# Row-maximum search of the attention phase: diagonal score blocks of several row blocks batched into full-bank chunks, with the chunk list, slot plan and the PE and DVE search steps adapted

A Trainium2 kernel in raw Bass, reviewed for correctness before it was run.

## The reference

~~~python
import numpy as np
import jax
import jax.numpy as jnp
def _softmax(x, axis=-1):
    return jax.nn.softmax(x, axis=axis)
def _gelu(x):
    return jax.nn.gelu(x, approximate=True)
def _silu(x):
    return jax.nn.silu(x)
def _sigmoid(x):
    return jax.nn.sigmoid(x)
def _layernorm(x, axis=-1, eps=1e-05):
    m = jnp.mean(x, axis=axis, keepdims=True)
    v = jnp.var(x, axis=axis, keepdims=True)
    return (x - m) / jnp.sqrt(v + eps)
def _scatter_add(tgt, idx, src, axis=0):
    return tgt.at[idx].add(src)
def _segment_sum(src, seg, n):
    return jax.ops.segment_sum(src, seg, n)
kernel_name = 'mk_prb_d1_jaxref_r4_e6b66f'
def setup_inputs(seed: int=0):
    np.random.seed(seed)
    _w = jnp.asarray
    def _L0_attn_setup():
        import jax, jax.numpy as jnp
        import numpy as np
        N_HEAD = 16
        R = 8
        THRESHOLD = 0.1
        def _causal_attention(Q, K, V):
            D = Q.shape[-1]
            scores = jnp.einsum('bhqd,bhkd->bhqk', Q, K) / jnp.sqrt(jnp.asarray(D, Q.dtype))
            T = Q.shape[2]
            causal = jnp.tril(jnp.ones((T, T), dtype=bool))
            scores = jnp.where(causal, scores, jnp.asarray(-jnp.inf, scores.dtype))
            probs = jax.nn.softmax(scores, axis=-1)
            return jnp.einsum('bhqk,bhkd->bhqd', probs, V)
        key = jax.random.key(seed)
        k1, k2, k3 = jax.random.split(key, 3)
        B, T, C = (2, 512, 512)
        fused_dim = 3 * C
        x = jax.random.normal(k1, (B, T, C), dtype=jnp.float32)
        W_attn = jax.random.normal(k2, (fused_dim, C), dtype=jnp.float32) * (1.0 / np.sqrt(C))
        W_proj = jax.random.normal(k3, (C, C), dtype=jnp.float32) * (1.0 / np.sqrt(C))
        w_std = jnp.ones((N_HEAD,), dtype=jnp.float32) * 0.5
        w_rec = jnp.ones((N_HEAD,), dtype=jnp.float32) * 0.3
        return {'x': x, 'W_attn': W_attn, 'W_proj': W_proj, 'w_std': w_std, 'w_rec': w_rec}
    _L0_attn_in = _L0_attn_setup()
    def _L0_ffn_setup():
        import jax, jax.numpy as jnp
        import numpy as np
        B, S, H, I = (1, 64, 512, 1536)
        def _quantized_matmul(x, w, scale):
            wq = w.astype(jnp.float8_e4m3fn).astype(x.dtype)
            y = jnp.einsum('bsi,io->bso', x, wq)
            return y * scale
        key = jax.random.key(seed)
        ks = jax.random.split(key, 7)
        return {'x': jax.random.normal(ks[0], (B, S, H), dtype=jnp.float32), 'gate_w': jax.random.normal(ks[1], (H, I), dtype=jnp.float32) * 0.02, 'up_w': jax.random.normal(ks[2], (H, I), dtype=jnp.float32) * 0.02, 'down_w': jax.random.normal(ks[3], (I, H), dtype=jnp.float32) * 0.02, 'gate_scale': jax.random.uniform(ks[4], (I,), dtype=jnp.float32, minval=0.5, maxval=1.5), 'up_scale': jax.random.uniform(ks[5], (I,), dtype=jnp.float32, minval=0.5, maxval=1.5), 'down_scale': jax.random.uniform(ks[6], (H,), dtype=jnp.float32, minval=0.5, maxval=1.5)}
    _L0_ffn_in = _L0_ffn_setup()
    _d = {'L0_attn_x': _L0_attn_in['x'], 'L0_attn_W_attn': _L0_attn_in['W_attn'], 'L0_attn_W_proj': _L0_attn_in['W_proj'], 'L0_attn_w_std': _L0_attn_in['w_std'], 'L0_attn_w_rec': _L0_attn_in['w_rec'], 'L0_ffn_gate_w': _L0_ffn_in['gate_w'], 'L0_ffn_up_w': _L0_ffn_in['up_w'], 'L0_ffn_down_w': _L0_ffn_in['down_w'], 'L0_ffn_gate_scale': _L0_ffn_in['gate_scale'], 'L0_ffn_up_scale': _L0_ffn_in['up_scale'], 'L0_ffn_down_scale': _L0_ffn_in['down_scale']}
    _x0 = _d['L0_attn_x']
    _d['L0_attn_x'] = jax.random.normal(jax.random.fold_in(jax.random.key(seed), 1), (1, 4096, 512), dtype=_x0.dtype)
    del _x0
    return _d
def reference(L0_attn_x, L0_attn_W_attn, L0_attn_W_proj, L0_attn_w_std, L0_attn_w_rec, L0_ffn_gate_w, L0_ffn_up_w, L0_ffn_down_w, L0_ffn_gate_scale, L0_ffn_up_scale, L0_ffn_down_scale):
    def _L0_attn_ref(x, W_attn, W_proj, w_std, w_rec):
        import jax, jax.numpy as jnp
        import numpy as np
        N_HEAD = 16
        R = 8
        THRESHOLD = 0.1
        def _causal_attention(Q, K, V):
            D = Q.shape[-1]
            scores = jnp.einsum('bhqd,bhkd->bhqk', Q, K) / jnp.sqrt(jnp.asarray(D, Q.dtype))
            T = Q.shape[2]
            causal = jnp.tril(jnp.ones((T, T), dtype=bool))
            scores = jnp.where(causal, scores, jnp.asarray(-jnp.inf, scores.dtype))
            probs = jax.nn.softmax(scores, axis=-1)
            return jnp.einsum('bhqk,bhkd->bhqd', probs, V)
        B, T, C = x.shape
        H = N_HEAD
        head_dim = C // H
        D_std = head_dim - R
        q_std_end = H * D_std
        k_std_end = q_std_end + H * D_std
        v_end = k_std_end + C
        q_low_end = v_end + H * R
        fused = jnp.einsum('btc,fc->btf', x, W_attn)
        def split_heads(a, d):
            return a.reshape(B, T, H, d).transpose(0, 2, 1, 3)
        Q_std = split_heads(fused[..., :q_std_end], D_std)
        K_std = split_heads(fused[..., q_std_end:k_std_end], D_std)
        V = split_heads(fused[..., k_std_end:v_end], head_dim)
        Q_low = split_heads(fused[..., v_end:q_low_end], R)
        K_low = split_heads(fused[..., q_low_end:], R)
        use_ra = (w_rec > THRESHOLD).reshape(1, H, 1, 1)
        ws = jnp.sqrt(jnp.clip(w_std, 1e-08, None)).reshape(1, H, 1, 1)
        wr = jnp.sqrt(jnp.clip(w_rec, 1e-08, None)).reshape(1, H, 1, 1)
        Qf_low = jnp.where(use_ra, wr * K_low, ws * Q_low)
        Kf_low = jnp.where(use_ra, wr * Q_low, ws * K_low)
        Qf = jnp.concatenate([ws * Q_std, Qf_low], axis=-1)
        Kf = jnp.concatenate([ws * K_std, Kf_low], axis=-1)
        out = _causal_attention(Qf, Kf, V)
        out = out.transpose(0, 2, 1, 3).reshape(B, T, C)
        return jnp.einsum('btc,oc->bto', out, W_proj)
    def _L0_ffn_ref(x, gate_w, up_w, down_w, gate_scale, up_scale, down_scale):
        import jax, jax.numpy as jnp
        import numpy as np
        B, S, H, I = (1, 64, 512, 1536)
        def _quantized_matmul(x, w, scale):
            wq = w.astype(jnp.float8_e4m3fn).astype(x.dtype)
            y = jnp.einsum('bsi,io->bso', x, wq)
            return y * scale
        gate = jax.nn.silu(_quantized_matmul(x, gate_w, gate_scale))
        up = _quantized_matmul(x, up_w, up_scale)
        fuse = gate * up
        return _quantized_matmul(fuse, down_w, down_scale)
    x = L0_attn_x
    xn = _layernorm(x, axis=-1)
    x = x + _L0_attn_ref(xn, L0_attn_W_attn, L0_attn_W_proj, L0_attn_w_std, L0_attn_w_rec) + _L0_ffn_ref(xn, L0_ffn_gate_w, L0_ffn_up_w, L0_ffn_down_w, L0_ffn_gate_scale, L0_ffn_up_scale, L0_ffn_down_scale)
    return x
_drawn_inputs = setup_inputs
def setup_inputs(seed=0):
    import zlib
    import numpy as np
    out = dict(_drawn_inputs(seed))
    spreads = {'L0_attn_w_std': (0.5, 0.2), 'L0_attn_w_rec': (0.30000001192092896, 0.6)}
    factors = {}
    for name, (base, spread) in spreads.items():
        noise = np.random.default_rng([zlib.crc32(name.encode()), seed]).standard_normal(out[name].shape)
        drawn = base * np.exp(spread * noise) if base else spread * noise
        out[name] = jnp.asarray(drawn.astype(out[name].dtype))
    for name, factor in factors.items():
        out[name] = (out[name] * factor).astype(out[name].dtype)
    return out
~~~

## The kernel before

This version passed the check below.

Parts that the change does not touch are left out, as marked.

~~~python
import math
import concourse.bass as bass
from concourse import mybir
from contextlib import ExitStack
F32 = mybir.dt.float32
F16 = mybir.dt.float16
BF16 = mybir.dt.bfloat16
F8 = mybir.dt.float8e4
ALU = mybir.AluOpType
ACT = mybir.ActivationFunctionType
AX = mybir.AxisListType
P = 128
T = 4096
C = 512
H = 16
D = C // H
R = 8
DS = D - R
I = 1536
CC = C // P
IT = I // P
QT = 512
NT = T // QT
TB = QT // P
NB = T // P
ROWS = 3 * D
THRESHOLD = 0.1
EPS = 1e-5
MASKED = -1e30
LIFT = 18 * math.log(2.0) * math.sqrt(D)
EXP_SCALE = 1.0 / math.sqrt(D)
XN_SCALE = 256.0
W_TOP = 4096.0
FUSE_TOP = 32768.0
FP8_SLACK = 1.0625
NQK = 2 * CC
NACC = NQK + 2 * TB
NPRE = 3 * CC
PAIR_PARTS = ((0, 0), (0, 1), (1, 0))
def token_phase(nc, a, keep, scratch):
    with ExitStack() as ctx:
        sem = lambda name: ctx.enter_context(nc.semaphore(name))
        sb = lambda name, shape, dt: ctx.enter_context(nc.sbuf_tensor(name, shape, dt))
# ... lines 44 to 79 left out
        ps = [ctx.enter_context(nc.psum_tensor(f"tok_ps{n}", [P, QT], F32)) for n in range(8)]
# ... lines 81 to 180 left out
        def _(pool):
            for name in ("ident", "ident16", "mask_kq", "mask_qk"):
                nc.gpsimd.memset(keep[name][:, :], 0.0).then_inc(const_zero, 1)
            pool.wait_ge(const_zero, 4)
            for name in ("ident", "ident16"):
# ... lines 186 to 195 left out
            nc.gpsimd.partition_all_reduce(peak[:, 1, 0:3], peak[:, 0, 0:3], P,
                                           bass.bass_isa.ReduceOp.max).then_inc(peak_all, 1)
            def block_differences(t, c, first=False):
                n, m = CC + c, t * CC + c
                even, odd = (qk_part[:, n % 2, :, :].rearrange("p k (j two q) -> p k j two q", two=2, q=P)
# ... lines 201 to 211 left out
                if c % 2 == 0 and not (first and c == 0):
                    pool.wait_ge(kd_saved, t * 64 + c // 2 * 32)
                nc.gpsimd.tensor_tensor(high, wide, odd[:, 1, :, :], ALU.subtract).then_inc(kd_step, 1)
                pool.wait_ge(kd_step, t * (4 * CC) + (4 * c + 3))
                nc.gpsimd.tensor_tensor(wide, wide, odd[:, 1, :, :], ALU.subtract).then_inc(kd_step, 1)
                pool.wait_ge(kd_step, t * (4 * CC) + (4 * c + 4))
                nc.gpsimd.tensor_tensor(kd_part[:, 1, c % 2, :], kd_wide[:, :], kd_part[:, 0, c % 2, :],
# ... lines 219 to 232 left out
        def _(pe):
            def transposes(t, c):
# ... lines 235 to 239 left out
                for b in range(TB):
                    mm = nc.tensor.transpose(turn[c % 2][:, b * P:(b + 1) * P],
                                             xn[:, b, c * P:(c + 1) * P], keep["ident"][:, :])
                mm.then_inc(turned, 1)
            def tile(t, first=False, last=False):
                pe.wait_ge(xt_high, t * CC + CC)
                pe.wait_ge(xt_low, t * CC + CC)
                for n in range(NQK + TB):
# ... lines 248 to 255 left out
                    for c in range(CC):
                        for m, (wp, xp) in enumerate(PAIR_PARTS):
# ... lines 258 to 263 left out
                            else:
                                b = n - NQK
                                mm = nc.tensor.matmul(acc[n % 2][:, :],
                                                      xt_part[:, xp, c, b * P:(b + 1) * P],
                                                      w_v[:, wp, c, :], **edge)
                    mm.then_inc(acc_ready, 1)
                if first:
                    pe.wait_ge(wide_act, CC)
                    pe.wait_ge(wide_pool, CC)
                for i in range(IT):
                    for k in (0, 1):
                        if i >= 2:
                            pe.wait_ge(fuse_ready if k else silu_ready, t * IT + (i - 1))
                        for c in range(CC):
                            for part in (0, 1):
                                mm = nc.tensor.matmul(gu[k][i % 2][:, :],
# ... lines 280 to 282 left out
                                                      stop=(c == CC - 1 and part == 1))
                        mm.then_inc(up_ready if k else gate_ready, 1)
                if first:
                    pe.wait_ge(wide_act, NPRE // 2)
                    pe.wait_ge(wide_pool, NPRE // 2)
                for b in range(TB):
# ... lines 289 to 293 left out
                    for i in range(IT):
# ... lines 295 to 299 left out
                        for part in (0, 1):
                            mm = nc.tensor.matmul(acc[n % 2][:, :],
                                                  fuse_part[:, part, i, b * P:(b + 1) * P],
                                                  down[:, i, :], start=(i == 0 and part == 0),
                                                  stop=(i == IT - 1 and part == 1))
                    mm.then_inc(acc_ready, 1)
                    if not last:
                        for c in ((0, 1), (2,), (3,), ())[b]:
# ... lines 308 to 316 left out
        def _(act):
# ... lines 318 to 338 left out
            def turn_high(t, c):
                act.wait_ge(turned, t * CC + (c + 1))
                nc.scalar.activation(xt_part[:, 0, c, :], turn[c % 2][:, :], ACT.Copy)\
                    .then_inc(xt_high, 1)
            def tile(t, first=False, last=False):
                for n in range(NQK):
                    act.wait_ge(acc_ready, t * NACC + (n + 1))
# ... lines 346 to 409 left out
        def _(dve):
            steps = [0]
            def then_step(ins):
                steps[0] += 1
                ins.then_inc(step, 1)
                dve.wait_ge(step, steps[0])
            def refine_root(r, v, tmp):
# ... lines 417 to 446 left out
            def slab_peaks(n):
                dve.wait_ge(slab_in[n % 2], 16 * (n // 2 + 1))
                nc.vector.tensor_reduce(slab_max[:, n:n + 1], stage[:, n % 2, :], AX.X, ALU.max,
                                        apply_absolute_value=True).then_inc(slab_peak, 1)
            def tile(t, first=False, last=False):
                for n in range(NQK):
                    dve.wait_ge(high_ready, t * (NQK + TB) + (n + 1))
# ... lines 454 to 474 left out
                if first:
# ... lines 476 to 489 left out
                    then_step(nc.vector.tensor_scalar(down_scale[:, :], down_scale[:, :],
                                                      factor[:, 4:5], None, ALU.mult))
                    then_step(nc.vector.tensor_scalar(up_scale[:, :], gu_scale[:, 1, :], factor[:, 5:6],
                                                      1.0 / XN_SCALE, ALU.mult, ALU.mult))
# ... lines 494 to 520 left out
                for b in range(TB):
# ... lines 522 to 524 left out
                    dve.wait_ge(down_scaled, t * TB + (b + 1))
                    xb = keep["x"][:, bass.ds(t * TB + b, 1), :].rearrange("p b c -> p (b c)")
                    nc.vector.tensor_tensor(xb, xb, ffn_out[:, b % 2, :], ALU.add)
                    if not last:
                        for c in ((0, 1), (2,), (3,), ())[b]:
                            turn_low(t + 1, c)
            dve.wait_ge(small_in, 64)
            then_step(nc.vector.tensor_scalar(feat[:, 2:4, :], feat[:, 2:4, :], 1e-8, None, ALU.max))
            then_step(nc.vector.tensor_scalar(use_ra[:, 0, :], head_w[:, :], THRESHOLD, None, ALU.is_gt))
            then_step(nc.vector.tensor_scalar(use_ra[:, 1, :], use_ra[:, 0, :], -1.0, 1.0,
                                              ALU.mult, ALU.add))
            then_step(nc.vector.tensor_reduce(peak[:, 0, 5:7], gu_scale[:, :, :], AX.X, ALU.max,
                                              apply_absolute_value=True))
            tile_stats(0)
            variances(0, TB)
            for m in range(3):
                dve.wait_ge(raw_in[m], 16)
                ins = nc.vector.tensor_reduce(peak[:, 0, m:m + 1], raw[:, m, :, :]
                                              .rearrange("p c f -> p (c f)"), AX.X, ALU.max,
                                              apply_absolute_value=True)
            ins.then_inc(peak_ready, 1)
            low = [raw[:, m, :, :].rearrange("p c (h d) -> p c h d", h=H)[:, :, :, DS:D] for m in (0, 1)]
            for k, (m, u) in enumerate(((0, 1), (1, 0), (1, 1), (0, 0))):
                for c in range(CC):
                    ins = nc.vector.tensor_tensor(low_t[k][:, c, :, :], low[m][:, c, :, :],
                                                  use_ra[:, u, :].unsqueeze(2).broadcast_to([P, H, R]),
                                                  ALU.mult)
            then_step(ins)
            for m in (0, 1):
                for c in range(CC):
                    ins = nc.vector.tensor_tensor(low[m][:, c, :, :], low_t[2 * m][:, c, :, :],
                                                  low_t[2 * m + 1][:, c, :, :], ALU.add)
                ins.then_inc(swapped, 1)
            dve.wait_ge(swapped, 2)
            dve.wait_ge(peak_all, 1)
            then_step(nc.vector.reduce_max(factor[:, 6:7], peak[:, 1, 0:3], AX.X))
            then_step(nc.vector.tensor_scalar(factor[:, 6:7], factor[:, 6:7], 1e-30, 1.0 / W_TOP,
                                              ALU.max, ALU.mult))
            nc.vector.tensor_scalar(factor[:, 1:2], factor[:, 6:7], 1.0 / XN_SCALE, None, ALU.mult)
            then_step(nc.vector.reciprocal(factor[:, 0:1], factor[:, 6:7]))
            nc.vector.tensor_scalar(keep["v_scale"][:, 0:1], factor[:, 0:1], FUSE_TOP / (C * W_TOP), None,
                                    ALU.mult)
            nc.vector.tensor_scalar(keep["v_scale"][:, 1:2], factor[:, 6:7], C * W_TOP / FUSE_TOP, None,
                                    ALU.mult).then_inc(w_factor, 1)
            dve.wait_ge(root_ready, 1)
# ... lines 570 to 572 left out
            for m in range(3):
                dve.wait_ge(w_high, m + 1)
                high, lowp = ((w_qk[:, m, 0, :, :], w_qk[:, m, 1, :, :]) if m < 2
                              else (w_v[:, 0, :, :], w_v[:, 1, :, :]))
                flat = lambda x: x.rearrange("p c f -> p (c f)")
                nc.vector.scalar_tensor_tensor(out=flat(lowp), in0=flat(raw[:, m, :, :]),
                                               scalar=factor[:, 0:1], in1=flat(high),
                                               op0=ALU.mult, op1=ALU.subtract).then_inc(w_split, 1)
                if m == 0:
                    for c in range(CC):
                        turn_low(0, c)
                    dve.wait_ge(feat_root, 1)
                    refine_root(feat[:, 5:7, :], feat[:, 2:4, :], feat_step[:, :, :])
                    then_step(nc.vector.tensor_scalar(feat[:, 1, :], feat[:, 3, :], THRESHOLD, None,
                                                      ALU.is_gt))
                    then_step(nc.vector.tensor_tensor(feat[:, 7, :], feat[:, 4, :], feat[:, 1, :],
                                                      ALU.mult))
                    then_step(nc.vector.tensor_tensor(feat[:, 6, :], feat[:, 6, :], feat[:, 7, :],
                                                      ALU.mult))
                    then_step(nc.vector.tensor_scalar(feat[:, 7, :], feat[:, 7, :], -1.0, 1.0,
                                                      ALU.mult, ALU.add))
                    then_step(nc.vector.tensor_tensor(feat[:, 5, :], feat[:, 5, :], feat[:, 7, :],
                                                      ALU.mult))
                    then_step(nc.vector.tensor_tensor(feat[:, 5, :], feat[:, 5, :], feat[:, 6, :],
                                                      ALU.add))
                    then_step(nc.vector.tensor_scalar(feat[:, 0, :], feat[:, 5, :], factor[:, 1:2], None,
                                                      ALU.mult))
                    nc.vector.tensor_scalar(gu_scale[:, 0, :], gu_scale[:, 0, :],
                                            1.0 / XN_SCALE, None, ALU.mult).then_inc(factors_ready, 1)
            tile(0, first=True)
            with dve.Fori(1, NT - 1) as t:
                tile(t)
            tile(NT - 1, last=True)
def score_pairs():
    pairs = []
    for i in range(NT):
        for j in range(0, TB * i, 2):
            pairs.append((i, [(j, 0, 0, QT, False), (j + 1, 0, QT, QT, False)]))
        j = TB * i
        pairs.append((i, [(j, 0, 0, QT, True), (j + 1, P, QT, QT - P, True)]))
        pairs.append((i, [(j + 2, 2 * P, 0, QT - 2 * P, True), (j + 3, 3 * P, 2 * P, QT - 3 * P, True)]))
    return pairs
PAIR_WIDTH = 2 * (QT // P)
def max_chunks():
    chunks = []
    for r in range(NB):
        paired = r // 2 * 2
        for j in range(0, paired, PAIR_WIDTH):
            chunks.append((r, j, min(PAIR_WIDTH, paired - j), True))
        chunks.append((r, paired, r + 1 - paired, False))
    return chunks
PAIRS = score_pairs()
CHUNKS = max_chunks()
NPAIR = len(PAIRS)
NIT = 2 * NPAIR
NCHUNK = len(CHUNKS)
PAIRED = [c for c in range(NCHUNK) if CHUNKS[c][3]]
NPAIRED = len(PAIRED)
paired_before = lambda c: sum(1 for p in PAIRED if p < c)
MAXIMA = NB // PAIR_WIDTH + 1
FIRST_SLOT = 4
LAST_SLOT = NPAIR - 6
PV_LAG = 2
OUT_LAG = 1
NP_BUF = 4
PACE = 2.3
LOADS = 9 * 16
RING = 3
HALF = H // 2
LAST_IT = HALF - 1
def width_of(n):
    return sum(st[3] for st in PAIRS[n % NPAIR][1])
def chunk_slots():
    span = [width_of(n) if FIRST_SLOT <= n < LAST_SLOT else 0 for n in range(NPAIR)]
    total, done, slot, slots = sum(width for _, _, width, _ in CHUNKS), 0, FIRST_SLOT, []
    for _, _, width, _ in CHUNKS:
        while (done + width / 2) * sum(span) >= total * sum(span[:slot + 1]) and slot < LAST_SLOT - 1:
            slot += 1
        slots.append(slot)
        done += width
    return slots
CHUNK_SLOT = chunk_slots()
def chunks_at(slot):
    return [c for c in range(NCHUNK) if CHUNK_SLOT[c] == slot]
def in_last_head(n, last):
    return last and n >= NPAIR
def split_of(n, last=False):
    width = width_of(n)
    if in_last_head(n, last):
        return min(width, 512)
    searched = sum((CHUNKS[c][2] * P // (2 if CHUNKS[c][3] else 1)) + 100 for c in chunks_at(n % NPAIR))
    split = int((searched + width) / (1 + PACE)) // 32 * 32
    return width if width - split < 64 else split
def dve_before(n, last=False):
    return sum(1 for m in range(n) if width_of(m) > split_of(m, last))
NDVE = dve_before(NIT)
def tile_end(i):
    return (i + 1) * (i + 2) - 1
def tile_due(i):
    return tile_end(i) + 9 if i >= 0 else 0
def unit_slot(u):
    i, c = divmod(u, CC)
    return tile_due(i - 1) + (c + 1) * (tile_due(i) - tile_due(i - 1)) // CC
NUNIT = NT * CC
units_in = lambda slot: [u for u in range(NUNIT) if unit_slot(u) == slot]
pieces_in = lambda slot: [(i, slot - tile_due(i) - 3) for i in range(NT) if 0 <= slot - tile_due(i) - 3 < TB]
TAIL = tile_due(NT - 1) + 3 + TB + 1
def attention_phase(nc, a, keep, scratch, out):
    with ExitStack() as ctx:
        sem = lambda name: ctx.enter_context(nc.semaphore(name))
        sb = lambda name, shape, dt: ctx.enter_context(nc.sbuf_tensor(name, shape, dt))
        q_sb = [sb(f"q_sb{k}", [P, T], F16) for k in (0, 1)]
        k_sb = [sb(f"k_sb{k}", [P, T], F16) for k in (0, 1)]
        v_sb = [sb(f"v_sb{k}", [P, NB, P], BF16) for k in (0, 1)]
        probs = sb("probs", [P, NP_BUF, 2 * QT], F32)
        probs_low = sb("probs_low", [P, NP_BUF, 2 * QT], F16)
        out_sb = sb("out_sb", [P, 2, QT], F32)
        kd_sb = [sb(f"kd_sb{k}", [P, T // 2], F16) for k in (0, 1)]
        ticket = sb("ticket", [1, 4], F32)
        row_max = sb("row_max", [P, NB, MAXIMA], F32)
        excess = sb("excess", [P, 2, QT], F32)
        head_max = sb("head_max", [P, NB], F32)
        shift = sb("shift", [NB, P], F16)
        w_raw = probs[:, :, :].rearrange("p b q -> p (b q)")[:, 0:CC * C]
        w_proj = sb("w_proj_sb", [P, 2, CC, C], F16)
        w_peak = sb("w_peak", [P, 2], F32)
        w_factor = sb("w_factor", [P, 3], F32)
        parts = sb("parts", [P, RING, 4, QT], F32)
        attn = sb("attn", [P, 2, QT], F32)
        attn_part = sb("attn_part", [P, 2, 2, CC, QT], F16)
        scores = [ctx.enter_context(nc.psum_tensor(f"scores{n}", [P, 2 * QT], F32)) for n in (0, 1)]
        search = [ctx.enter_context(nc.psum_tensor(f"search{n}", [P, QT], F32)) for n in (0, 1)]
        out_ps = [ctx.enter_context(nc.psum_tensor(f"out_ps{n}", [P, QT], F32)) for n in (0, 1)]
        probs_high = probs[:, :, :].rearrange("p b q -> p (b q)").bitcast(BF16)\
            .rearrange("p (b q two) -> p b q two", b=NP_BUF, two=2)
        filled = sem("filled")
        qk_loaded = [sem("qk_loaded0"), sem("qk_loaded1")]
        v_loaded = [sem("v_loaded0"), sem("v_loaded1")]
        shift_loaded = [sem("shift_loaded0"), sem("shift_loaded1")]
        scores_ready = sem("scores_ready")
        exp_done = sem("exp_done")
        low_pool = sem("low_pool")
        low_dve = sem("low_dve")
        pv_done = sem("pv_done")
        out_copied = sem("out_copied")
        out_saved = [sem("out_saved0"), sem("out_saved1")]
        diff_ready = sem("diff_ready")
        search_ready = sem("search_ready")
        excess_ready = sem("excess_ready")
        search_used = sem("search_used")
        max_ready = sem("max_ready")
        max_turned = sem("max_turned")
        shift_ready = sem("shift_ready")
        w_in = sem("w_in")
        peak_ready = sem("peak_ready")
        peak_all = sem("peak_all")
        w_step = sem("w_step")
        w_high = sem("w_high")
        w_split = sem("w_split")
        parts_in = [sem(f"parts_in{k}") for k in range(RING)]
        parts_added = sem("parts_added")
        out_step = sem("out_step")
        attn_ready = sem("attn_ready")
        attn_high = sem("attn_high")
        attn_low = sem("attn_low")
        proj_ready = sem("proj_ready")
        y_ready = sem("y_ready")
        y_saved = sem("y_saved")
        block = ctx.enter_context(nc.Block())
        def banks_of(base, c):
            if base is first and c % 2 == 1:
                return scores[0][:, 0:QT], scores[0][:, QT:2 * QT]
            return search[0], search[1]
        def pe_search_diff(pe, base, b, c):
            r, j, blocks, _ = CHUNKS[c]
            if base is not first:
                pe.wait_ge(excess_ready, base["paired"] + paired_before(c))
            elif paired_before(c - 1) > 0:
                pe.wait_ge(excess_ready, paired_before(c - 1))
            width = blocks * P // 2
            nc.tensor.matmul(banks_of(base, c)[0][:, 0:width], q_sb[b][0:ROWS, r * P:(r + 1) * P],
                             kd_sb[b][0:ROWS, j * P // 2:j * P // 2 + width], start=True, stop=True)\
                .then_inc(diff_ready, 1)
        def pe_search(pe, base, b, c):
            r, j, blocks, paired = CHUNKS[c]
            bank = banks_of(base, c)[1]
            if c == 0:
                pe.wait_ge(qk_loaded[b], base["loads"][b])
                if base is not first:
                    pe.wait_ge(shift_ready, base["head"])
            if base is not first:
                pe.wait_ge(search_used, base["chunk"] + c)
            elif c >= 2:
                pe.wait_ge(search_used, c - 1)
            keys = k_sb[b][0:ROWS, j * P:(j + blocks) * P]
            if paired:
                keys = keys.rearrange("p (j two q) -> p j two q", two=2, q=P)[:, :, 1, :]
                width = blocks * P // 2
                out = bank[:, 0:width].rearrange("p (j q) -> p j q", q=P)
            else:
                width = blocks * P
                out = bank[:, 0:width]
            mm = nc.tensor.matmul(out, q_sb[b][0:ROWS, r * P:(r + 1) * P], keys, start=True, stop=paired)
            if not paired:
                mm = nc.tensor.matmul(bank[:, width - P:width], keep["ident16"][:, :],
                                      keep["mask_qk"][:, :], start=False, stop=True)
            mm.then_inc(search_ready, 1)
        def act_search(act, base, c):
            width, n = CHUNKS[c][2] * P // 2, paired_before(c)
            act.wait_ge(diff_ready, base["paired"] + (n + 1))
            if n >= 2:
                act.wait_ge(search_used, base["chunk"] + (PAIRED[n - 2] + 1))
            elif base is not first:
                act.wait_ge(search_used, base["chunk"] - (NCHUNK - PAIRED[n - 2] - 1))
            nc.scalar.activation(excess[:, n % 2, 0:width], banks_of(base, c)[0][:, 0:width], ACT.Relu)\
                .then_inc(excess_ready, 1)
        def dve_search(dve, base, c):
            r, j, blocks, paired = CHUNKS[c]
            bank = banks_of(base, c)[1]
            dve.wait_ge(search_ready, base["chunk"] + (c + 1))
            if paired:
                width, n = blocks * P // 2, paired_before(c)
                dve.wait_ge(excess_ready, base["paired"] + (n + 1))
                nc.vector.memset(ticket[:, n % 4:n % 4 + 1], 0.0)
                ins = nc.vector.tensor_tensor_reduce(excess[:, n % 2, 0:width], excess[:, n % 2, 0:width],
                                                     bank[:, 0:width], 1.0, MASKED, ALU.add, ALU.max,
                                                     row_max[:, r, j // PAIR_WIDTH:j // PAIR_WIDTH + 1])
            else:
                ins = nc.vector.reduce_max(row_max[:, r, MAXIMA - 1:MAXIMA], bank[:, 0:blocks * P], AX.X)
            ins.then_inc(search_used, 1)
        def dve_max(dve, base):
            dve.wait_ge(search_used, base["chunk"] + NCHUNK)
            nc.vector.reduce_max(head_max[:, :], row_max[:, :, :], AX.X).then_inc(max_ready, 1)
        def pe_turn(pe, base):
            pe.wait_ge(max_ready, base["head"] + 1)
            nc.tensor.transpose(search[0][0:NB, 0:P], head_max[:, :], keep["ident"][:, :])\
                .then_inc(max_turned, 1)
        def dve_shift(dve, base, b):
            dve.wait_ge(max_turned, base["head"] + 1)
            dve.wait_ge(shift_loaded[1 - b], base["shifts"][1 - b])
            nc.vector.tensor_scalar(shift[:, :], search[0][0:NB, 0:P], -1.0, LIFT, ALU.mult, ALU.add)\
                .then_inc(shift_ready, 1)
        def sp_shift(sp, base, b):
            sp.wait_ge(shift_ready, base["head"] + 1)
            sp.dma_start(q_sb[b][ROWS:ROWS + 1, :],
                         shift[:, :]).then_inc(shift_loaded[b], 16)
        def sp_load(sp, head, b):
            rows = bass.ds(head * D, D)
            for at, part in ((0, 0), (1, 0), (2, 1)):
                sp.dma_start(q_sb[b][at * D:(at + 1) * D, :], scratch["qk"][0, part, rows, :])\
                    .then_inc(qk_loaded[b], 16)
            for at, part in ((0, 0), (1, 1), (2, 0)):
                sp.dma_start(k_sb[b][at * D:(at + 1) * D, :], scratch["qk"][1, part, rows, :])\
                    .then_inc(qk_loaded[b], 16)
                sp.dma_start(kd_sb[b][at * D:(at + 1) * D, :], scratch["kd"][part, rows, :])\
                    .then_inc(qk_loaded[b], 16)
        def sp_load_v(sp, head, b):
            sp.dma_start(v_sb[b][:, :, :], scratch["v"].rearrange("(n p) h m -> p n h m", p=P)
                         [:, :, bass.ds(head, 1), :].rearrange("p n h m -> p n (h m)"))\
                .then_inc(v_loaded[b], 16)
        def search_base(it, s):
            b = 1 - s
            return {"chunk": it * (2 * NCHUNK) + (s + 1) * NCHUNK,
                    "paired": (it * 2 + (s + 1)) * NPAIRED, "head": it * 2 + (s + 1),
                    "loads": {b: it * LOADS + (1 if s == 0 else 2) * LOADS},
                    "shifts": {s: it * 16 + 16}}
        first = {"chunk": 0, "paired": 0, "head": 0, "loads": {0: LOADS}, "shifts": {1: 0}}
        @block.gpsimd
        def _(pool):
            for b in (0, 1):
                nc.gpsimd.memset(k_sb[b][ROWS:ROWS + 1, :], 1.0).then_inc(filled, 1)
                pool.wait_ge(filled, b + 1)
            nc.gpsimd.memset(row_max[:, :, :], MASKED).then_inc(filled, 1)
            pool.wait_ge(peak_ready, 1)
            nc.gpsimd.partition_all_reduce(w_peak[:, 1:2], w_peak[:, 0:1], P,
                                           bass.bass_isa.ReduceOp.max).then_inc(peak_all, 1)
            def low_part(it, n, last=False):
                pool.wait_ge(exp_done, it * NIT + (n + 1))
                pool.wait_ge(pv_done, it * NIT + (n + 1))
                width = split_of(n, last)
                nc.gpsimd.tensor_tensor(probs_low[:, n % NP_BUF, 0:width], probs[:, n % NP_BUF, 0:width],
                                        probs_high[:, n % NP_BUF, 0:width, 1], ALU.subtract)\
                    .then_inc(low_pool, 1)
            with pool.Fori(0, LAST_IT) as it:
                for n in range(NIT):
                    low_part(it, n)
            for n in range(NPAIR):
                low_part(LAST_IT, n, last=True)
            for slot in range(TAIL):
                if slot < NPAIR:
                    low_part(LAST_IT, NPAIR + slot, last=True)
                for u in units_in(slot + 1):
                    pool.wait_ge(parts_in[u % RING], 16 * (u // RING + 1))
                    nc.gpsimd.tensor_tensor(parts[:, u % RING, 0, :], parts[:, u % RING, 0, :],
                                            parts[:, u % RING, 1, :], ALU.add).then_inc(parts_added, 1)
        @block.tensor
        def _(pe):
            pe.sem_inc(pv_done, NP_BUF)
            pe.wait_ge(filled, 3)
            for c in range(NCHUNK):
                if CHUNKS[c][3]:
                    pe_search_diff(pe, first, 0, c)
                pe_search(pe, first, 0, c)
            pe_turn(pe, first)
            def score_pair(it, n):
                head, k = divmod(n, NPAIR)
                s = head % 2
                if k == 0:
# ... lines 881 to 883 left out
                i, steps = PAIRS[k]
                for j, q0, col, width, diag in steps:
                    out = scores[n % 2][:, col:col + width]
                    mm = nc.tensor.matmul(out, k_sb[s][0:ROWS + 1, j * P:(j + 1) * P],
                                          q_sb[s][0:ROWS + 1, i * QT + q0:(i + 1) * QT],
                                          start=True, stop=not diag)
                    if diag:
                        mm = nc.tensor.matmul(out[:, 0:P], keep["ident16"][:, :],
                                              keep["mask_kq"][:, :], start=False, stop=True)
                mm.then_inc(scores_ready, 1)
            def product_step(it, n, x, last=False):
                head, k = divmod(n, NPAIR)
                s = head % 2
                i, steps = PAIRS[k]
                tile = head * NT + i
                j, q0, col, width, _ = steps[x]
                if x == 0:
                    if k == 0:
# ... lines 902 to 907 left out
                for part in (0, 1):
                    rhs = (probs_high[:, n % NP_BUF, col:col + width, 1] if part == 0
                           else probs_low[:, n % NP_BUF, col:col + width])
                    mm = nc.tensor.matmul(out_ps[tile % 2][:, q0:QT], v_sb[s][:, j, :], rhs,
                                          start=(j == 0 and part == 0),
                                          stop=(j == TB * (i + 1) - 1 and part == 1))
                if x == len(steps) - 1:
                    mm.then_inc(pv_done, 1)
            def slot(it, n, last=False):
                if n + 1 < NIT or not last:
                    score_pair(it, n + 1)
                head, k = divmod(n, NPAIR)
                base = search_base(it, head) if head < 2 and not (last and head == 1) else None
                work = list(chunks_at(k)) if base else []
                halves = [(c, half) for c in work for half in (0, 1) if half or CHUNKS[c][3]]
                first_few, middle = (len(halves) + 1) // 3, (2 * len(halves) + 2) // 3
                for x, some in enumerate((halves[:first_few], halves[first_few:middle], halves[middle:])):
                    for c, half in some:
                        (pe_search if half else pe_search_diff)(pe, base, 1 - head, c)
                    if x < 2 and n >= PV_LAG:
                        product_step(it, n - PV_LAG, x, last)
                if base and k == LAST_SLOT:
                    pe_turn(pe, base)
            score_pair(0, 0)
            for n in range(PV_LAG):
                slot(0, n)
            with pe.Fori(0, LAST_IT) as it:
                for n in range(PV_LAG, NIT + PV_LAG):
# ... lines 936 to 938 left out
            for n in range(NPAIR, NPAIR + TAIL):
# ... lines 940 to 944 left out
                for i, b in pieces_in(n - NPAIR):
# ... lines 946 to 952 left out
                    for c in range(CC):
                        for p, (ap, wp) in enumerate(PAIR_PARTS):
                            mm = nc.tensor.matmul(search[m % 2][:, :],
                                                  attn_part[:, i % 2, ap, c, b * P:(b + 1) * P],
                                                  w_proj[:, wp, c, :], start=(c == 0 and p == 0),
                                                  stop=(c == CC - 1 and p == 2))
                    mm.then_inc(proj_ready, 1)
        @block.vector
        def _(dve):
# ... lines 962 to 981 left out
            nc.vector.tensor_scalar(shift[:, :], search[0][0:NB, 0:P], -1.0, LIFT, ALU.mult, ALU.add)\
                .then_inc(shift_ready, 1)
            def slot(it, n, last=False):
                head, k = divmod(n, NPAIR)
                base = None if last and head == 1 else search_base(it, head)
# ... lines 987 to 1039 left out
        def _(act):
# ... lines 1041 to 1064 left out
            LAG = PV_LAG + OUT_LAG
            for n in range(LAG):
                exp_pair(0, n)
            def slot(it, n):
                for at, lo, hi in ((n - 1, 1, None), (n, 0, 1)):
                    head, k = divmod(at, NPAIR)
# ... lines 1071 to 1095 left out
        def _(sp):
# ... lines 1097 to 1107 left out
            def head(it, s, load):
                for i in range(NT):
                    if i == NT - 1:
                        sp_shift(sp, search_base(it, s), 1 - s)
                        if load:
                            sp.wait_ge(scores_ready, it * NIT + (s + 1) * NPAIR)
                            sp_load(sp, it * 2 + (s + 2), s)
                    store_output(it, s, i)
                if load:
                    sp.wait_ge(pv_done, it * NIT + ((s + 1) * NPAIR + NP_BUF))
                    sp_load_v(sp, it * 2 + (s + 2), s)
            def store_y(i):
                sp.wait_ge(y_ready, (i + 1) * TB)
                sp.dma_start(out[i * QT:(i + 1) * QT, :].rearrange("(b p) c -> p b c", p=P),
                             keep["x"][:, i * TB:(i + 1) * TB, :]).then_inc(y_saved, 16)
            with sp.Fori(0, LAST_IT) as it:
                for s in (0, 1):
# ... lines 1125 to 1145 left out
def build(nc, a, out):
    scratch = {
        "qk": nc.dram_tensor("qk_scratch", (2, 2, C, T), F16).ap(),
        "kd": nc.dram_tensor("kd_scratch", (2, C, T // 2), F16).ap(),
        "v": nc.dram_tensor("v_scratch", (T, H, P), BF16).ap(),
        "out": nc.dram_tensor("out_scratch", (4, C, T), F32).ap(),
    }
    with ExitStack() as ctx:
        sb = lambda c, name, shape, dt: c.enter_context(nc.sbuf_tensor(name, shape, dt))
# ... lines 1155 to 1164 left out
def kernel(**inputs):
# ... lines 1166 to 1192 left out
    args = {n: nc.dram_tensor(f"in_{n}", v.shape, _mybir.dt.from_np(v.dtype), kind="ExternalInput").ap()
            for n, v in data.items()}
    out = nc.dram_tensor("out", (T, C), F32, kind="ExternalOutput").ap()
# ... lines 1196 to 1199 left out
~~~

## The change

The search for each row's largest score ends every row block with a small unpaired chunk of one or two key blocks. The change gathers these into chunks that fill a 512-column PSUM bank: four even row blocks of one key block each, or two odd row blocks of two. One `reduce_max` then writes several rows of `row_max`. The chunk count falls from 104 to 84, so VectorE issues fewer instructions and there are fewer semaphore handshakes, and the slot plan and the Pool/DVE split are re-weighted to match.

~~~diff
--- before.py
+++ after.py
@@ -617,10 +617,13 @@
     chunks = []
     for r in range(NB):
         paired = r // 2 * 2
         for j in range(0, paired, PAIR_WIDTH):
-            chunks.append((r, j, min(PAIR_WIDTH, paired - j), True))
-        chunks.append((r, paired, r + 1 - paired, False))
+            chunks.append(([r], j, min(PAIR_WIDTH, paired - j), True))
+        if r % (2 * TB) == 2 * TB - 2:
+            chunks.append((list(range(r - 2 * TB + 2, r + 1, 2)), None, 1, False))
+        if r % TB == TB - 1:
+            chunks.append(([r - 2, r], None, 2, False))
     return chunks
 PAIRS = score_pairs()
 CHUNKS = max_chunks()
 NPAIR = len(PAIRS)
@@ -642,15 +645,16 @@
 LAST_IT = HALF - 1
 def width_of(n):
     return sum(st[3] for st in PAIRS[n % NPAIR][1])
 def chunk_slots():
+    blocks_of = lambda chunk: len(chunk[0]) * chunk[2]
     span = [width_of(n) if FIRST_SLOT <= n < LAST_SLOT else 0 for n in range(NPAIR)]
-    total, done, slot, slots = sum(width for _, _, width, _ in CHUNKS), 0, FIRST_SLOT, []
-    for _, _, width, _ in CHUNKS:
-        while (done + width / 2) * sum(span) >= total * sum(span[:slot + 1]) and slot < LAST_SLOT - 1:
+    total, done, slot, slots = sum(blocks_of(c) for c in CHUNKS), 0, FIRST_SLOT, []
+    for chunk in CHUNKS:
+        while (done + blocks_of(chunk) / 2) * sum(span) >= total * sum(span[:slot + 1]) and slot < LAST_SLOT - 1:
             slot += 1
         slots.append(slot)
-        done += width
+        done += blocks_of(chunk)
     return slots
 CHUNK_SLOT = chunk_slots()
 def chunks_at(slot):
     return [c for c in range(NCHUNK) if CHUNK_SLOT[c] == slot]
@@ -659,9 +663,9 @@
 def split_of(n, last=False):
     width = width_of(n)
     if in_last_head(n, last):
         return min(width, 512)
-    searched = sum((CHUNKS[c][2] * P // (2 if CHUNKS[c][3] else 1)) + 100 for c in chunks_at(n % NPAIR))
+    searched = sum((CHUNKS[c][2] * P // 2 if CHUNKS[c][3] else QT) + 100 for c in chunks_at(n % NPAIR))
     split = int((searched + width) / (1 + PACE)) // 32 * 32
     return width if width - split < 64 else split
 def dve_before(n, last=False):
     return sum(1 for m in range(n) if width_of(m) > split_of(m, last))
@@ -743,9 +747,9 @@
             if base is first and c % 2 == 1:
                 return scores[0][:, 0:QT], scores[0][:, QT:2 * QT]
             return search[0], search[1]
         def pe_search_diff(pe, base, b, c):
-            r, j, blocks, _ = CHUNKS[c]
+            (r,), j, blocks, _ = CHUNKS[c]
             if base is not first:
                 pe.wait_ge(excess_ready, base["paired"] + paired_before(c))
             elif paired_before(c - 1) > 0:
                 pe.wait_ge(excess_ready, paired_before(c - 1))
@@ -753,9 +757,9 @@
             nc.tensor.matmul(banks_of(base, c)[0][:, 0:width], q_sb[b][0:ROWS, r * P:(r + 1) * P],
                              kd_sb[b][0:ROWS, j * P // 2:j * P // 2 + width], start=True, stop=True)\
                 .then_inc(diff_ready, 1)
         def pe_search(pe, base, b, c):
-            r, j, blocks, paired = CHUNKS[c]
+            rows, j, blocks, paired = CHUNKS[c]
             bank = banks_of(base, c)[1]
             if c == 0:
                 pe.wait_ge(qk_loaded[b], base["loads"][b])
                 if base is not first:
@@ -763,20 +767,21 @@
             if base is not first:
                 pe.wait_ge(search_used, base["chunk"] + c)
             elif c >= 2:
                 pe.wait_ge(search_used, c - 1)
-            keys = k_sb[b][0:ROWS, j * P:(j + blocks) * P]
             if paired:
-                keys = keys.rearrange("p (j two q) -> p j two q", two=2, q=P)[:, :, 1, :]
-                width = blocks * P // 2
-                out = bank[:, 0:width].rearrange("p (j q) -> p j q", q=P)
+                (r,), width = rows, blocks * P // 2
+                odd = k_sb[b][0:ROWS, j * P:(j + blocks) * P]\
+                    .rearrange("p (j two q) -> p j two q", two=2, q=P)[:, :, 1, :]
+                mm = nc.tensor.matmul(bank[:, 0:width].rearrange("p (j q) -> p j q", q=P),
+                                      q_sb[b][0:ROWS, r * P:(r + 1) * P], odd, start=True, stop=True)
             else:
                 width = blocks * P
-                out = bank[:, 0:width]
-            mm = nc.tensor.matmul(out, q_sb[b][0:ROWS, r * P:(r + 1) * P], keys, start=True, stop=paired)
-            if not paired:
-                mm = nc.tensor.matmul(bank[:, width - P:width], keep["ident16"][:, :],
-                                      keep["mask_qk"][:, :], start=False, stop=True)
+                for x, r in enumerate(rows):
+                    nc.tensor.matmul(bank[:, x * width:(x + 1) * width], q_sb[b][0:ROWS, r * P:(r + 1) * P],
+                                     k_sb[b][0:ROWS, (r + 1) * P - width:(r + 1) * P], start=True, stop=False)
+                    mm = nc.tensor.matmul(bank[:, (x + 1) * width - P:(x + 1) * width], keep["ident16"][:, :],
+                                          keep["mask_qk"][:, :], start=False, stop=True)
             mm.then_inc(search_ready, 1)
         def act_search(act, base, c):
             width, n = CHUNKS[c][2] * P // 2, paired_before(c)
             act.wait_ge(diff_ready, base["paired"] + (n + 1))
@@ -786,20 +791,21 @@
                 act.wait_ge(search_used, base["chunk"] - (NCHUNK - PAIRED[n - 2] - 1))
             nc.scalar.activation(excess[:, n % 2, 0:width], banks_of(base, c)[0][:, 0:width], ACT.Relu)\
                 .then_inc(excess_ready, 1)
         def dve_search(dve, base, c):
-            r, j, blocks, paired = CHUNKS[c]
+            rows, j, blocks, paired = CHUNKS[c]
             bank = banks_of(base, c)[1]
             dve.wait_ge(search_ready, base["chunk"] + (c + 1))
             if paired:
                 width, n = blocks * P // 2, paired_before(c)
                 dve.wait_ge(excess_ready, base["paired"] + (n + 1))
                 nc.vector.memset(ticket[:, n % 4:n % 4 + 1], 0.0)
                 ins = nc.vector.tensor_tensor_reduce(excess[:, n % 2, 0:width], excess[:, n % 2, 0:width],
                                                      bank[:, 0:width], 1.0, MASKED, ALU.add, ALU.max,
-                                                     row_max[:, r, j // PAIR_WIDTH:j // PAIR_WIDTH + 1])
+                                                     row_max[:, rows[0], j // PAIR_WIDTH:j // PAIR_WIDTH + 1])
             else:
-                ins = nc.vector.reduce_max(row_max[:, r, MAXIMA - 1:MAXIMA], bank[:, 0:blocks * P], AX.X)
+                ins = nc.vector.reduce_max(row_max[:, rows[0]:rows[-1] + 1:2, MAXIMA - 1],
+                                           bank[:, :].rearrange("p (r q) -> p r q", q=blocks * P), AX.X)
             ins.then_inc(search_used, 1)
         def dve_max(dve, base):
             dve.wait_ge(search_used, base["chunk"] + NCHUNK)
             nc.vector.reduce_max(head_max[:, :], row_max[:, :, :], AX.X).then_inc(max_ready, 1)
~~~

## The check

The check is the build for the chip, then a run in the instruction-level simulator with its race detector on. The run must end, and the outputs must be finite and agree with the reference within bounds. The ways it can end:

A. it passes
B. a data race: two accesses to the same memory (SBUF, PSUM or DRAM) that nothing orders, a PSUM bank conflict among them
C. a semaphore race: a wait that different increments can meet, or an increment or clear that is not ordered with a wait and can change what the wait sees
D. deadlock or hang: instructions wait on each other for ever, whether the build finds the cycle, the simulator stops, or the run times out
E. NaN or inf turns up in an output or on the way
F. wrong values: finite, but they differ from the reference by more than the check allows
G. a read of memory that was never written or still holds another tile's data, or an access out of bounds
H. the build refuses the kernel: no space, an operand or instruction that the hardware rules do not allow, or a check of the builder such as low-precision accumulation
I. the chip stops the program with an error

## The review, before the run

**Chunk list, worked out.** With TB = 4, rows 0 and 1 have `paired == 0` and no longer emit anything of their own. Row 2 emits `([2], 0, 2, True)`, row 3 emits `([3], 0, 2, True)` and then `([1, 3], None, 2, False)`. Chunk 0 is therefore now a paired chunk. Before the change it was `(0, 0, 1, False)`, an unpaired one. There are 72 paired and 4 + 8 unpaired chunks, so NCHUNK = 84.

**Least trusted place: the wait for the loads of q, k and kd.** The only visible wait for these loads is in `pe_search`: `if c == 0: pe.wait_ge(qk_loaded[b], base["loads"][b])`. For a paired chunk, PE issues `pe_search_diff` before `pe_search`. With the old list, chunk 0 had no diff half, so this wait preceded every search matmul.

Now the prologue runs as follows:
- `pe.wait_ge(filled, 3)` covers only Pool's memsets of `k_sb` row 96 and of `row_max`.
- `pe_search_diff(pe, first, 0, 0)` follows. Here `base is first` and `paired_before(-1)` is 0, so it waits for nothing.
- Its matmul reads `q_sb[0][0:ROWS, 256:384]` and `kd_sb[0][0:ROWS, 0:128]`.
- Only then does `pe_search(..., 0)` wait for `qk_loaded[0] >= 144`.

SP's DMAs in `sp_load` write those same bytes and signal only `qk_loaded`. Nothing orders the DMA writes with this read, whichever happens first in simulated time. Pool's memsets may take long enough for the data to have landed, but that is not an ordering.

The same hole recurs in the loop. `pe_search_diff` with c = 0 waits only for `excess_ready >= base["paired"]`, which says that the diff halves of the previous search have been drained. The reload of buffer 1-s is signalled through `qk_loaded[1-s]`, again waited for one matmul too late. The `shift_ready` wait that kept `search[0]` for `dve_shift` has also slipped behind the first write to `search[0]`. That one is probably covered by `score_pair`'s wait at k == 0, whose lines are not shown.

**NaN or stale data.** The attention tensors probably reuse space that the token phase wrote, so an early read is more likely stale than NaN. The race detector should object first.

**Closed suspicions.**
- Coverage of `row_max[..., MAXIMA - 1]`: even groups {0,2,4,6} to {24,26,28,30} and odd groups {1,3} to {29,31} cover all 32 rows.
- Key slice `(r + 1) * P - width:(r + 1) * P`: block r for even rows and blocks r-1, r for odd rows, as before.
- PSUM bits: each `start=True` clears the bank's bits, but the earlier sub-group has already had its mask added. The PSUM page of the Trainium skill says that only bits are cleared, not data. `score_pair` already uses this pattern.
- Bank size: 4 × 128 and 2 × 256 both fill exactly 512 fp32 columns, so the DVE read of `bank[:, :]` finds every column written.
- Bank reuse in the prologue: `search_used >= c - 1` and `excess_ready >= paired_before(c - 1)` both cover chunk c-2, the last user of that parity.
- Excess buffers: NPAIRED = 72 is even, so `PAIRED[n - 2]` with a negative index still names the right buffer of the previous search.
- Counts: one `search_ready` and one `search_used` per chunk, and bases that scale with NCHUNK. No cycle of waits appears.
- `split_of`: an oversized split falls into `width - split < 64` and returns the width.
- The shapes of the reduce agree, [P, 4] from [P, 4, 128] and [P, 2] from [P, 2, 256]. The stepped slice `rows[0]:rows[-1] + 1:2` is the only build risk seen.

**Chances.** A 4%, B 86%, C 1%, D 1%, E 2%, F 1%, G 3%, H 2%, I 0%.

Forecast: B.

## The result

The version read memory that it had not written, or went out of bounds.

~~~text
RuntimeError: Attempt to read data for sbuf tensor kd_sb0 (id: 51) accessed memory that's potentially conflicting with
  - fuse_part (line 43, 
~~~

## The repair

A later version passed the same check. Against the failing version:

~~~diff
--- before.py
+++ after.py
@@ -743,33 +743,33 @@
         y_ready = sem("y_ready")
         y_saved = sem("y_saved")
         block = ctx.enter_context(nc.Block())
         def banks_of(base, c):
             if base is first and c % 2 == 1:
                 return scores[0][:, 0:QT], scores[0][:, QT:2 * QT]
             return search[0], search[1]
         def pe_search_diff(pe, base, b, c):
             (r,), j, blocks, _ = CHUNKS[c]
+            if c == 0:
+                pe.wait_ge(qk_loaded[b], base["loads"][b])
+                if base is not first:
+                    pe.wait_ge(shift_ready, base["head"])
             if base is not first:
                 pe.wait_ge(excess_ready, base["paired"] + paired_before(c))
             elif paired_before(c - 1) > 0:
                 pe.wait_ge(excess_ready, paired_before(c - 1))
             width = blocks * P // 2
             nc.tensor.matmul(banks_of(base, c)[0][:, 0:width], q_sb[b][0:ROWS, r * P:(r + 1) * P],
                              kd_sb[b][0:ROWS, j * P // 2:j * P // 2 + width], start=True, stop=True)\
                 .then_inc(diff_ready, 1)
         def pe_search(pe, base, b, c):
             rows, j, blocks, paired = CHUNKS[c]
             bank = banks_of(base, c)[1]
-            if c == 0:
-                pe.wait_ge(qk_loaded[b], base["loads"][b])
-                if base is not first:
-                    pe.wait_ge(shift_ready, base["head"])
             if base is not first:
                 pe.wait_ge(search_used, base["chunk"] + c)
             elif c >= 2:
                 pe.wait_ge(search_used, c - 1)
             if paired:
                 (r,), width = rows, blocks * P // 2
                 odd = k_sb[b][0:ROWS, j * P:(j + blocks) * P]\
                     .rearrange("p (j two q) -> p j two q", two=2, q=P)[:, :, 1, :]
                 mm = nc.tensor.matmul(bank[:, 0:width].rearrange("p (j q) -> p j q", q=P),
~~~

## Which parts matter

Each of these was run through the same check:

- only the part of the repair at lines 752 to 752 (from `if base is not first:`) of the failing version: passed the check
- only the part of the repair at lines 763 to 766 (from `if c == 0:`) of the failing version: read memory that it had not written, or went out of bounds, as before

## Why

**The lines at fault.** The wait for the loads of q, k and kd stands only in `pe_search`:

`if c == 0:` / `pe.wait_ge(qk_loaded[b], base["loads"][b])`

It protects every search read only if `pe_search` issues the first search matmul. In the passing version it did. Row block 0 has `paired = 0`, so chunk 0 was `(0, 0, 1, False)`, which has no diff half.

The change no longer emits a chunk when the loop is at row blocks 0 and 1; they go into later batched chunks. Row block 2 now emits the first entry, `([2], 0, 2, True)`. Chunk 0 is paired, and for a paired chunk PE calls `pe_search_diff` before `pe_search`.

**Order of events in the prologue.**
1. PE passes `pe.wait_ge(filled, 3)`. That counts Pool's two memsets of row 96 of `k_sb` and one of `row_max`. None of them touches `kd_sb`.
2. `pe_search_diff(pe, first, 0, 0)` runs. `base is first`, and `paired_before(-1)` is 0, so neither branch waits.
3. Its matmul reads `q_sb[0][0:96, 256:384]` and `kd_sb[0][0:96, 0:128]`.
4. Only after that does `pe_search` wait for `qk_loaded[0] >= 144`, the nine loads of `sp_load` at 16 each.

The attention tensors come from their own `ExitStack`, and the message shows that `kd_sb0` lies over bytes of `fuse_part`, a tensor that the token phase reads. When the matmul read `kd_sb0`, those bytes had not all been rewritten by the loads. The simulator refuses a read of bytes that still belong to an earlier tensor, hence case G.

The trip can be fixed by counting. In the printed code only `pe_search_diff` reads `kd_sb0`, and any later read follows the wait in `pe_search` for chunk 0 of the prologue, and hence the complete first load. So the refused read is the diff matmul of chunk 0 in the prologue.

**What the repair does.** It adds the two waits at the head of `pe_search_diff` for `c == 0` and removes them from `pe_search`.

- The insertion alone passed. It is the cure. At 144 all nine loads have landed, and the buffer's next loads are not issued until the head's scores are done, so no other increments can fill the count. PE reads only data that has arrived, so this is an ordering and not a silenced check.
- The removal alone failed as before. It is tidying: with the waits placed earlier on the same engine, the later copies do nothing.

Within the insertion, only the `qk_loaded` wait can act on the failing read, because `shift_ready` is guarded by `if base is not first`. The two lines were not run apart.

The slot plan, the batched matmuls, the strided `reduce_max` and `split_of` play no part in the fault itself. The repair leaves them as they are and the check passes.

**Not settled.** The message is cut off, and it does not say whether `q_sb0` had landed. The same gap existed for chunk 0 of every later search that reads a reloaded buffer 1-s, where the reload was waited for one matmul too late. The run stopped before reaching it, so whether it would have been reported, and whether moving `shift_ready` was needed, is not run.

## On a chip

Yes, it could do harm: the code leaves the PE read unordered with the DMAs that fill `kd_sb0`, and the Trainium skill's page "DMA: Bandwidth & Descriptors" says that only the full completion count shows that data has landed. A matmul that came early would use leftover token-phase bytes, which can give a wrong maximum and so a wrong shift, with nothing in the printed code to report it. Whether the loads would in practice have landed in time on a chip is not shown.

## The review in hindsight

The review found the cause exactly: chunk 0 becomes paired, `pe_search_diff` runs first, and `qk_loaded` is waited for one matmul too late. It gave the same operands as the code and quoted the right wait. It then chose B with 86% and left G at 3%.

The step that went wrong is "The race detector should object first." The sentence before it, that an early read is "more likely stale than NaN", fits the result. The review did not connect stale bytes with G and took the order of the checkers for granted. Stale bytes of an earlier tensor are G too, because the simulator refuses such a read outright.

The printed code made that outcome likely. The prologue read is the first read of `kd_sb[0]` in a phase with its own `ExitStack`, so its bytes may still belong to a token-phase tensor. In `sp_load`, the ninth and last load goes to `kd_sb`, while PE waited only for three memsets. The review did say that the attention tensors "probably reuse space that the token phase wrote", but did not carry that through to the letter.

Its closed suspicions (coverage of `row_max`, key slices, bank clearing, counts) agree with the repaired version, which keeps all of those lines and passes.

## What to carry to other kernels

When a change reorders or regroups a work list, look at what the new first entry is and which function issues its first operand read. A wait guarded by `c == 0` does not protect what the same engine issues before it, so it must stand before the first access of the first entry that it is meant to guard, whatever kind that entry is. If the unprotected read is the first read of a buffer laid over an earlier phase's memory, the simulator may refuse it as another tensor's bytes, perhaps before any race is reported.
